# A change to a kernel

A Trainium2 kernel in raw Bass. Each change is traced through the code before it is run; then its result is given, and at the end why.

## The inputs

From the reference program:

~~~python
kernel_name = 'mk_audio_tower_d1_tok_audfeat2048_r4_898000'
~~~

The reference program's inputs, by name, type and shape:

~~~text
x: float32 [64, 750, 1]
L0_tok_W: float32 [512, 128]
L0_tok_b: float32 [512]
L0_attn_Wq: float32 [512, 2048]
L0_attn_bq: float32 [2048]
L0_attn_Wk: float32 [512, 2048]
L0_attn_bk: float32 [2048]
L0_attn_Wv: float32 [512, 2048]
L0_attn_bv: float32 [2048]
L0_attn_Wo: float32 [2048, 512]
L0_attn_bo: float32 [512]
L0_ffn_gate_w: float32 [2816, 512]
L0_ffn_down_w: float32 [512, 1408]
L0_ffn_gate_norm_w: float32 [512]
L0_ffn_down_norm_w: float32 [1408]
~~~

## The kernel

This version passes the check below. Parts that the changes do not touch are left out, as marked.

~~~python
from contextlib import ExitStack
import numpy as np
import concourse.bass as bass
from concourse import mybir
F32 = mybir.dt.float32
F32R = mybir.dt.float32r
BF16 = mybir.dt.bfloat16
ALU = mybir.AluOpType
ACT = mybir.ActivationFunctionType
AX = mybir.AxisListType
P = 128
B, SEQ = 64, 750
PATCH = 128
HOP = PATCH // 2
T = (SEQ - PATCH) // HOP + 1
N = B * T
NT = N // P
D = 512
KT = D // P
H = 16
DH = 128
PAIRS = H // 2
INTER = 1408
FT = INTER // P
EPS = 1e-5
SCALE = float(np.float32(1.0) / np.sqrt(np.float32(DH)))
MAGIC = 12582912.0
MASKED = -1.0e30
UNIT = 1024
GATE_UNITS = FT
DOWN_UNITS = (FT + 1) // 2
HALF_B = B // 2
GROUPS = (12, 10, 10)
GROUP_OFF = (0, 12, 22)
ROWS = tuple(T * g for g in GROUPS)
PACKED = (0, ROWS[0], ROWS[0] + ROWS[1])
R = ROWS[0]
HALF_N = T * HALF_B
TH = N // 2
STEP = ("s0", "s1", "fold_k", "s2", "s3", "fold_v", "t0", "t1", "turn", "t2", "t3", "bias_v",
        "o0", "o1", "k0", "o2", "o3", "k1", "k2", "k3", "v0", "v1", "v2", "w0", "w1", "w2")
BANK = {use: n % 3 for n, use in enumerate(STEP)}
QSTEP = ("turn_q", "fold_q", "q0", "q1", "q2", "q3")
QBANK = {use: n % 3 for n, use in enumerate(QSTEP)}
UNITS_FROM = 2
# ... lines 46 to 53 left out
def build(nc, x, tok_w, tok_b, wq, bq, wk, bk, wv, bv, wo, bo, gate_w, down_w, gate_g, down_g, mask, ident, out):
    with ExitStack() as ctx:
        def sb(name, shape, dt=F32):
            return ctx.enter_context(nc.sbuf_tensor(name, shape, dt))
        def sem(name):
            return ctx.enter_context(nc.semaphore(name))
        acc = ctx.enter_context(nc.psum_tensor("acc", [P, NT, D], F32))
        ring = ctx.enter_context(nc.psum_tensor("ring", [P, 3, 512], F32))
# ... lines 62 to 65 left out
        ones = sb("ones", [P, P])
        neg_half = sb("neg_half", [P, NT])
        bias_cols = sb("bias_cols", [P, 3 * H])
        pair_bias = sb("pair_bias", [P, 2, 2])
        tok_b_all = sb("tok_b_all", [P, D])
        res_b_all = sb("res_b_all", [P, D])
        centred = sb("centred", [P, KT, P + 2])
        stats = sb("stats", [P, NT, 6])
        moments = sb("moments", [P, NT, 2])
        var_eps = sb("var_eps", [P, NT])
        rstd = sb("rstd", [P, NT])
# ... lines 77 to 114 left out
        w_deq = sb("w_deq", [P, 2])
# ... lines 116 to 127 left out
        def in_queries(cols, dt=F32):
            words = cols if dt == F32 else cols // 2
            v = queries[:, taken[0]:taken[0] + words]
            taken[0] += words
            return v if dt == F32 else v.bitcast(dt)
        h2 = in_queries(NT * D).rearrange("p (t d) -> p t d", d=D)
        y_ln = in_queries(NT * D).rearrange("p (t d) -> p t d", d=D)
        result = y_ln
        q_in = in_queries(NT * D, BF16).rearrange("p (t d) -> p t d", d=D)
        q_in_t = in_queries(2 * D, BF16).rearrange("p (s d) -> p s d", d=D)
        sig = in_queries(2 * D).rearrange("p (s d) -> p s d", d=D)
        upper = gate_raw[:, :, :].rearrange("p u n -> p (u n)")[:, GATE_UNITS * UNIT // 2:]
        hid = upper[:, 0:2 * INTER].rearrange("p (s n) -> p s n", n=INTER)
        hid_q = upper[:, 2 * INTER:3 * INTER].bitcast(BF16).rearrange("p (s n) -> p s n", n=INTER)
        hid_t = upper[:, 3 * INTER:4 * INTER].bitcast(BF16).rearrange("p (s n) -> p s n", n=INTER)
        norms = wkv_sb[:, :, :, :].rearrange("p a k n -> p (a k n)")
        gate_g_all, down_g_all = norms[:, 0:D], norms[:, D:D + INTER]
        stats2 = sb("stats2", [P, NT, 6])
        moments2 = sb("moments2", [P, NT, 2])
        c_in = {n: sb(f"in_{n}", [P, NT]) for n in ("var", "rstd", "sq", "ms", "rms", "amax", "clip", "inv", "scale", "deq")}
        c_hid = {n: sb(f"hid_{n}", [P, NT]) for n in ("sq", "ms", "rms", "amax", "clip", "inv", "scale", "deq")}
        ld_x, ld_id, ld_tokw, ld_tokb, ld_mask, ld_bias, ld_rows = (sem(f"ld_{n}") for n in (
            "x", "id", "tokw", "tokb", "mask", "bias", "rows"))
        ld_wq = [sem(f"ld_wq{n}") for n in range(2)]
        ld_wk, ld_wv, ld_wo = (sem(f"ld_{n}") for n in ("wk", "wv", "wo"))
        ld_gate, ld_down, st_out = sem("ld_gate"), sem("ld_down"), sem("st_out")
        ring_clear, const_sb, neg_half_sb, row_sum_set, wdeq_sb, deq_sb = (
            sem(n) for n in ("ring_clear", "const_sb", "neg_half_sb", "row_sum_set", "wdeq_sb", "deq_sb"))
        w_turned, pt_turned, tok_mean, emb_ready, emb_opened, bias_turned, scaled_turned, rstd_spread, rstd_turned = (
            sem(n) for n in ("w_turned", "pt_turned", "tok_mean", "emb_ready", "emb_opened", "bias_turned", "scaled_turned",
                             "rstd_spread", "rstd_turned"))
        wt_emb_sb, pt_raw_sb, centred_sb, h_emb_sb, stats_sb, moments_sb, var_sb, rstd_sb = (
            sem(n) for n in ("wt_emb_sb", "pt_raw_sb", "centred_sb", "h_emb_sb", "stats_sb", "moments_sb",
                             "var_sb", "rstd_sb"))
        scaled_sb, diag_sb, pt_hi_sb, pt_lo_sb, rstd_all_sb, rstd_group_sb, bias_sb, id16_sb, mask_sb, resb_sb = (
            sem(n) for n in ("scaled_sb", "diag_sb", "pt_hi_sb", "pt_lo_sb", "rstd_all_sb", "rstd_group_sb",
                             "bias_sb", "id16_sb", "mask_sb", "resb_sb"))
        foldq_ready, foldq_sb, turnq_ready, aqhi_sb, aqlo_sb, q_ready, q_biased, q_sb = (sem(n) for n in (
            "foldq_ready", "foldq_sb", "turnq_ready", "aqhi_sb", "aqlo_sb", "q_ready", "q_biased", "q_sb"))
        s_ready, max_sb, exp_sb, inv_sb, probs_sb, t_ready, t_sb = (sem(n) for n in (
# ... lines 168 to 174 left out
        abs_sb, abs_two_sb, sums_ready, mean_sb, clip_sb, wscale_sb, scaled_w, tern_sb, wt_ready, wt_sb = (
            sem(n) for n in ("abs_sb", "abs_two_sb", "sums_ready", "mean_sb", "clip_sb", "wscale_sb",
                             "scaled_w", "tern_sb", "wt_ready", "wt_sb"))
        h2_sb, chain, in_var_sb, in_rstd_sb, y_sb, in_sq_sb, in_ms_sb, in_rms_sb, in_v_sb, q_in_sb = (
            sem(n) for n in ("h2_sb", "chain", "in_var_sb", "in_rstd_sb", "y_sb", "in_sq_sb", "in_ms_sb",
                             "in_rms_sb", "in_v_sb", "q_in_sb"))
        qt_ready, qt_sb, glu_ready, sig_sb, gated_sb, hid_sb, hid_sq_sb, hid_g_sb = (sem(n) for n in (
            "qt_ready", "qt_sb", "glu_ready", "sig_sb", "gated_sb", "hid_sb", "hid_sq_sb", "hid_g_sb"))
        hid_ms_sb, hid_rms_sb, hid_v_sb, hid_q_sb, ht_ready, ht_sb, down_ready, result_sb = (sem(n) for n in (
            "hid_ms_sb", "hid_rms_sb", "hid_v_sb", "hid_q_sb", "ht_ready", "ht_sb", "down_ready", "result_sb"))
        rstd_packed_sb, ptg_sb, ld_norms, acc_final = (sem(n) for n in ("rstd_packed_sb", "ptg_sb", "ld_norms", "acc_final"))
        def tb(ap, b0, nb):
            return ap.rearrange("p (t b) -> p t b", b=B)[:, :, b0:b0 + nb]
# ... lines 188 to 191 left out
        def chunk(i, n):
            return bass.ds(i * 2 * DH, 2 * DH) if not isinstance(i, int) else slice(i * 2 * DH, (i + 1) * 2 * DH)
# ... lines 194 to 199 left out
        def _(sp):
# ... lines 201 to 206 left out
            with nc.allow_non_contiguous_dma(reason="512 words of the embedding's bias, one per partition"):
                sp.dma_start(tok_wb[:, :, P:P + 1], tok_b.rearrange("(k p a) -> p k a", p=P, a=1)).then_inc(ld_tokw, 16)
            sp.dma_start(tok_b_all[:, :], tok_b.rearrange("(a d) -> a d", a=1).to_broadcast([P, D])).then_inc(ld_tokb, 16)
            wq_v = wq.rearrange("(k p) n -> p k n", p=P)
            wk_v = wk.rearrange("(k p) n -> p k n", p=P)
# ... lines 212 to 214 left out
                sp.dma_start(wq_sb[:, n, :, :], wq_v[:, :, chunk(n, 2)]).then_inc(ld_wq[n], 16)
            for n, bias in enumerate((bq, bk, bv)):
                sp.dma_start(bias_rows[n * H:(n + 1) * H, :], bias.rearrange("(h d) -> h d", d=DH)).then_inc(ld_bias, 16)
            sp.dma_start(mask32[:, :], mask).then_inc(ld_mask, 16)
            with sp.Fori(1, PAIRS // 2) as i:
                for n in range(2):
                    sp.wait_ge(foldq_ready, 2 * i + (n - 1))
                    sp.dma_start(wq_sb[:, n, :, :], wq_v[:, :, chunk(2 * i + n, 2)]).then_inc(ld_wq[n], 16)
            sp.dma_start(wk_sb[:, :, :], wk_v[:, :, chunk(0, 2)]).then_inc(ld_wk, 16)
            sp.dma_start(wv_sb[:, :, :], wv_v[:, :, chunk(0, 2)]).then_inc(ld_wv, 16)
            sp.dma_start(wo_sb[:, :, :], wo_v[:, 0:2, :]).then_inc(ld_wo, 16)
            sp.dma_start(res_b_all[:, :], bo.rearrange("(a d) -> a d", a=1).to_broadcast([P, D])).then_inc(ld_rows, 16)
            for u in range(0, GATE_UNITS):
                sp.dma_start(gate_raw[:, u, :].rearrange("p (r n) -> p r n", n=D),
                             gate_w.rearrange("(r u p) n -> p u r n", p=P, r=2)[:, u, :, :]).then_inc(ld_gate, 16)
# ... lines 230 to 252 left out
        def _(pe):
            read = {bank: (ring_clear, 1) for bank in range(3)}
            def take(bank, then_read):
                pe.wait_ge(*read[bank])
                read[bank] = then_read
                return ring[:, bank, :]
# ... lines 259 to 294 left out
            for t in range(NT):
                pe.matmul(acc[:, t, :], pt_raw[:, t * P:(t + 1) * P], w_t, start=True, stop=False)\
                    .then_inc(emb_opened, 1)
            pe.wait_ge(scaled_sb, NT)
            for bank, tiles in ((2, range(4)), (0, range(4, NT))):
                r = take(bank, (pt_lo_sb, 1 if bank == 2 else 2))
                for t in tiles:
                    m = pe.transpose(r[:, (t % 4) * P:(t % 4 + 1) * P], scaled[:, t, :], id32[:, :])
                m.then_inc(scaled_turned, 1)
            pe.wait_ge(diag_sb, NT)
            for bank, tiles in ((1, range(4)), (2, range(4, NT))):
                r = take(bank, (rstd_all_sb, bank))
# ... lines 307 to 441 left out
            def step(i, first=False, last=False):
                left = [] if first else [(h, t) for h in range(2) for t in range(NT)]
                def projections(k):
                    for _ in range(min(k, len(left))):
                        m = project(i - 1, *left.pop(0))
                        if not left:
                            m.then_inc(proj_done, 1)
                scores(i, 0)
                projections(1)
                scores(i, 1)
                projections(1)
                if not last:
                    fold_k(i + 1)
                scores(i, 2)
                projections(1)
                scores(i, 3)
                projections(1)
                if not last:
                    fold_v(i + 1)
                projections(1)
                turn_probs(i, 0)
                projections(1)
                turn_probs(i, 1)
                if not last:
                    turn_folds(i + 1)
                projections(1)
                turn_probs(i, 2)
                projections(1)
                turn_probs(i, 3)
                if not last:
                    spread_bias_v(i + 1)
                projections(2)
                weigh(i, 0)
                weigh(i, 1)
                if not last:
                    keys(i + 1, 0)
                weigh(i, 2)
                weigh(i, 3)
                if not last:
                    for n in range(1, 4):
                        keys(i + 1, n)
                    for n in range(3):
                        values(i + 1, n)
# ... lines 485 to 522 left out
            def turn_input(t):
                pe.wait_ge(q_in_sb, t + 1)
                take(0, (qt_sb, t + 1))
                for k in range(KT):
                    m = pe.transpose(ring16[:, 0, k * P:(k + 1) * P], q_in[:, t, k * P:(k + 1) * P], id16[:, :])
                m.then_inc(qt_ready, 1)
            def gate_up(t, c):
                n = 3 * t + c
                if n >= 2:
                    pe.wait_ge(hid_sb, n - 1)
                else:
                    pe.wait_ge(h2_sb, NT)
                if c == 0:
                    pe.wait_ge(qt_sb, t + 1)
                tiles = min(4, FT - 4 * c)
                for r in range(2):
                    dst = acc[:, 2 * (n % 2) + r, 0:tiles * P].rearrange("p (u n) -> p u n", n=P)
                    for k in range(KT):
                        m = pe.matmul(dst, q_in_t[:, t % 2, k * P:(k + 1) * P], gate_v[:, 4 * c:4 * c + tiles, k, r, :],
                                      start=(k == 0), stop=(k == KT - 1))
                    m.then_inc(glu_ready, 1)
            def turn_hidden(t):
                pe.wait_ge(hid_q_sb, t + 1)
                for bank, tiles in ((1, range(8)), (2, range(8, FT))):
                    take(bank, (ht_sb, 2 * t + bank))
                    for f in tiles:
                        m = pe.transpose(ring16[:, bank, f % 8 * P:(f % 8 + 1) * P],
                                         hid_q[:, t % 2, f * P:(f + 1) * P], id16[:, :])
                    m.then_inc(ht_ready, 1)
            def down(t):
                pe.wait_ge(ht_sb, 2 * t + 2)
                if t > 0:
                    pe.wait_ge(result_sb, t)
                for f in range(FT):
                    m = pe.matmul(acc[:, 4, :], hid_t[:, t % 2, f * P:(f + 1) * P], down_t[:, f * D:(f + 1) * D],
                                  start=(f == 0), stop=(f == FT - 1))
                m.then_inc(down_ready, 1)
            pe.wait_ge(wt_sb, turned + 2)
            turn_input(0)
            for t in range(NT):
                for c in range(3):
                    gate_up(t, c)
                if t + 1 < NT:
                    turn_input(t + 1)
                if t > 0:
                    turn_hidden(t - 1)
                    down(t - 1)
            turn_hidden(NT - 1)
            down(NT - 1)
        @block.scalar
        def _(act):
            def copy(dst, src, scale=1.0, bias=0.0):
                return act.activation(dst, src, ACT.Copy, scale=scale, bias=bias)
            for bank, cols in ((1, slice(0, 4 * P)), (2, slice(4 * P, N))):
                act.wait_ge(pt_turned, bank)
                copy(pt_raw[:, cols], ring[:, bank, 0:cols.stop - cols.start]).then_inc(pt_raw_sb, 1)
            act.wait_ge(bias_turned, 1)
            for n in range(3):
# ... lines 581 to 653 left out
            def step(i, last=False):
                exponentials(i, 0)
                exponentials(i, 1)
                if not last:
                    keep_fold(i + 1, 0)
                exponentials(i, 2)
                exponentials(i, 3)
                if not last:
                    keep_fold(i + 1, 1)
                keep_turned_probs(i, 0)
                keep_turned_probs(i, 1)
                if not last:
                    keep_turned(i + 1)
                keep_turned_probs(i, 2)
                keep_turned_probs(i, 3)
                if not last:
                    keep_bias_v(i + 1)
                keep_weighted(i, 0)
                keep_weighted(i, 1)
                if not last:
                    keep_keys(i + 1, 0)
                keep_weighted(i, 2)
                keep_weighted(i, 3)
                if not last:
                    for n in range(1, 4):
                        keep_keys(i + 1, n)
            def scale_gate(u):
                copy(gate_raw[:, span(u, 1), :], gate_raw[:, span(u, 1), :], scale=w_scale[:, 0:1], bias=MAGIC)\
                    .then_inc(scaled_w, 1)
            def scale_down(u, width=UNIT):
                unit = down_raw[:, span(u * UNIT, width)]
                copy(unit, unit, scale=w_scale[:, 1:2], bias=MAGIC).then_inc(scaled_w, 1)
# ... lines 686 to 703 left out
            scale_gate(GATE_UNITS - 1)
            scale_down(DOWN_UNITS - 1, UNIT // 2)
            step(PAIRS - 1, last=True)
            for t in range(NT):
                act.wait_ge(y_sb, t + 1)
                act.activation(q_in[:, t, :], y_ln[:, t, :], ACT.Square, accum_out=c_in["sq"][:, t:t + 1])\
                    .then_inc(in_sq_sb, 1)
            for t in range(NT):
                act.wait_ge(in_v_sb, t + 1)
                copy(q_in[:, t, :], y_ln[:, t, :], bias=-MAGIC).then_inc(q_in_sb, 1)
            def gates(t):
                for c in range(3):
                    n, w = 3 * t + c, min(4, FT - 4 * c) * P
                    act.wait_ge(glu_ready, 2 * n + 1)
                    if n >= 2:
                        act.wait_ge(gated_sb, n - 1)
                        act.wait_ge(hid_sb, n - 1)
                    act.activation(sig[:, n % 2, 0:w], acc[:, 2 * (n % 2), 0:w], ACT.Sigmoid,
                                   scale=c_in["deq"][:, t:t + 1]).then_inc(sig_sb, 1)
                act.wait_ge(hid_sb, 3 * t + 3)
                if t >= 2:
                    act.wait_ge(ht_ready, 2 * t - 2)
                act.activation(hid_q[:, t % 2, :], hid[:, t % 2, :], ACT.Square, accum_out=c_hid["sq"][:, t:t + 1])\
                    .then_inc(hid_sq_sb, 1)
            def round_hidden(t):
                act.wait_ge(hid_v_sb, t + 1)
                copy(hid_q[:, t % 2, :], hid[:, t % 2, :], bias=-MAGIC).then_inc(hid_q_sb, 1)
            act.wait_ge(deq_sb, 1)
            for t in range(NT):
                gates(t)
                if t > 0:
                    round_hidden(t - 1)
            round_hidden(NT - 1)
        @block.gpsimd
        def _(pool):
            pool.memset(ones[:, :], 1.0).then_inc(const_sb, 1)
            pool.memset(mean_w[:, :], 1.0 / D).then_inc(const_sb, 1)
            pool.memset(neg_half[:, :], -0.5).then_inc(neg_half_sb, 1)
            pool.wait_ge(neg_half_sb, 1)
            pool.wait_ge(var_sb, 1)
            pool.tensor_tensor(rstd[:, :], var_eps[:, :], neg_half[:, :], ALU.pow).then_inc(rstd_sb, 1)
            for part, (dst, src) in enumerate(((ptg_hi, pt_hi), (ptg_lo, pt_lo))):
                pool.wait_ge((pt_hi_sb, pt_lo_sb)[part], 2)
                for half in range(2):
                    for g, nb in enumerate(GROUPS):
                        pool.tensor_copy(dst[:, packed(half, g)].rearrange("p (t b) -> p t b", b=nb),
                                         tb(src[:, :], group_b0(half, g), nb)).then_inc(ptg_sb, 1)
            def take_queries(i):
                src = queries[:, span(i * 2 * N, 2 * N)].rearrange("p (h t b) -> p h t b", h=2, b=B)
                for half in range(2):
                    for g, nb in enumerate(GROUPS):
                        b0 = group_b0(half, g)
                        pool.tensor_copy(q_pair[:, :, packed(half, g)].rearrange("p h (t b) -> p h t b", b=nb),
                                         src[:, :, :, b0:b0 + nb]).then_inc(qpair_sb, 1)
            def take_biases(i):
                for n, col in enumerate((H + 2 * i + 2, 2 * H + 2 * i)):
                    pool.tensor_copy(pair_bias[:, n, :], bias_cols[:, span(col, 2)]).then_inc(pairb_sb, 1)
            def split_wo(i):
                pool.tensor_copy(wo_hi[:, :, :], wo_sb[:, :, :]).then_inc(wohi_sb, 1)
                pool.wait_ge(wohi_sb, i + 1)
                pool.tensor_tensor(wo_lo[:, :, :], wo_sb[:, :, :], wo_hi[:, :, :].bitcast(F32), ALU.subtract)\
                    .then_inc(wolo_sb, 1)
            pool.wait_ge(q_sb, 4 * PAIRS)
            take_queries(0)
            take_biases(0)
            pool.wait_ge(ld_wo, 16)
            split_wo(0)
            with pool.Fori(1, PAIRS) as i:
                pool.wait_ge(s_ready, 4 * i)
                take_queries(i)
                pool.wait_ge(proj_done, i)
                pool.wait_ge(ld_wo, 16 * i + 16)
                take_biases(i)
                split_wo(i)
            pool.wait_ge(in_var_sb, 1)
            pool.tensor_tensor(c_in["rstd"][:, :], c_in["var"][:, :], neg_half[:, :], ALU.pow).then_inc(in_rstd_sb, 1)
            pool.wait_ge(in_ms_sb, 1)
            pool.tensor_tensor(c_in["rms"][:, :], c_in["ms"][:, :], neg_half[:, :], ALU.pow).then_inc(in_rms_sb, 1)
            pool.wait_ge(ld_norms, 32)
            for t in range(NT):
                pool.wait_ge(hid_sq_sb, t + 1)
                pool.tensor_tensor(hid[:, t % 2, :], hid[:, t % 2, :], down_g_all, ALU.mult).then_inc(hid_g_sb, 1)
                pool.wait_ge(hid_ms_sb, t + 1)
                pool.tensor_tensor(c_hid["rms"][:, t:t + 1], c_hid["ms"][:, t:t + 1], neg_half[:, 0:1], ALU.pow)\
                    .then_inc(hid_rms_sb, 1)
        @block.vector
        def _(dve):
            done = [0]
            def linked(ins):
                done[0] += 1
                ins.then_inc(chain, 1)
                dve.wait_ge(chain, done[0])
            linked(dve.memset(tok_wb[:, :, P + 1:P + 2], 0.0))
            dve.memset(row_sum[:, :, :], 1.0).then_inc(row_sum_set, 1)
# ... lines 798 to 889 left out
            def step(i, last=False):
                maxima(i, 0)
                maxima(i, 1)
                normalise(i, 0)
                maxima(i, 2)
                normalise(i, 1)
                maxima(i, 3)
                normalise(i, 2)
                normalise(i, 3)
                if not last:
                    turned_rest(i + 1)
                weighted_rest(i, 0)
                weighted_rest(i, 1)
                if not last:
                    finish_keys(i + 1, 0)
                weighted_rest(i, 2)
                weighted_rest(i, 3)
                if not last:
                    for n in range(1, 4):
                        finish_keys(i + 1, n)
                    for n in range(3):
                        finish_values(i + 1, n)
# ... lines 912 to 920 left out
            def keep_turned_unit(n, dst, count, cols=UNIT):
                dve.wait_ge(wt_ready, count)
                dve.tensor_scalar(dst, ring16[:, BANK[f"w{n}"], 0:cols], -1.0, None, ALU.max).then_inc(wt_sb, 1)
# ... lines 924 to 935 left out
                finish_keys(0, n)
            for n in range(3):
                finish_values(0, n)
            dve.wait_ge(ld_rows, 16)
            dve.tensor_tensor(res_b_all[:, :], res_b_all[:, :], tok_b_all[:, :], ALU.add).then_inc(resb_sb, 1)
            dve.wait_ge(ld_gate, 16 * GATE_UNITS)
            dve.wait_ge(row_sum_set, 1)
            step(0)
            for n in range(4):
# ... lines 945 to 970 left out
            step(PAIRS - 1, last=True)
            keep_turned_unit(0, gate_t[:, (GATE_UNITS - 1) * UNIT:GATE_UNITS * UNIT], c + 1)
            keep_turned_unit(2, down_t[:, (DOWN_UNITS - 1) * UNIT:FT * D], c + 2, cols=UNIT // 2)
            dve.wait_ge(resb_sb, 1)
            for t in range(NT):
                dve.wait_ge(acc_final, t + 1)
                dve.tensor_tensor(h2[:, t, :], acc[:, t, :], res_b_all[:, :], ALU.add).then_inc(h2_sb, 1)
            for t in range(NT):
                dve.wait_ge(h2_sb, t + 1)
                linked(dve.bn_stats(stats2[:, t, :], h2[:, t, :]))
            for t in range(NT):
                linked(dve.bn_aggr(moments2[:, t, :], stats2[:, t, :]))
            dve.tensor_scalar(c_in["var"][:, :], moments2[:, :, 1], EPS, None, ALU.add).then_inc(in_var_sb, 1)
            dve.wait_ge(in_rstd_sb, 1)
            for t in range(NT):
                dve.tensor_scalar(y_ln[:, t, :], h2[:, t, :], moments2[:, t, 0:1], c_in["rstd"][:, t:t + 1],
                                  ALU.subtract, ALU.mult).then_inc(y_sb, 1)
            dve.wait_ge(in_sq_sb, NT)
            dve.tensor_scalar(c_in["ms"][:, :], c_in["sq"][:, :], 1.0 / D, EPS, ALU.mult, ALU.add).then_inc(in_ms_sb, 1)
            dve.wait_ge(in_rms_sb, 1)
            dve.wait_ge(ld_norms, 32)
            for t in range(NT):
                linked(dve.scalar_tensor_tensor(y_ln[:, t, :], y_ln[:, t, :], c_in["rms"][:, t:t + 1],
                                                gate_g_all, ALU.mult, ALU.mult))
            linked(dve.tensor_reduce(c_in["amax"][:, :], y_ln, AX.X, ALU.max, apply_absolute_value=True))
            linked(dve.tensor_scalar(c_in["clip"][:, :], c_in["amax"][:, :], 1e-5, None, ALU.max))
            linked(dve.reciprocal(c_in["inv"][:, :], c_in["clip"][:, :]))
            linked(dve.tensor_scalar(c_in["scale"][:, :], c_in["inv"][:, :], 127.0, None, ALU.mult))
            for t in range(NT):
                dve.tensor_scalar(y_ln[:, t, :], y_ln[:, t, :], c_in["scale"][:, t:t + 1], MAGIC, ALU.mult, ALU.add)\
                    .then_inc(in_v_sb, 1)
            dve.wait_ge(wdeq_sb, 1)
            dve.tensor_scalar(c_in["deq"][:, :], c_in["clip"][:, :], w_deq[:, 0:1], None, ALU.mult).then_inc(deq_sb, 1)
            def keep_input(t):
                dve.wait_ge(qt_ready, t + 1)
                dve.tensor_scalar(q_in_t[:, t % 2, :], ring16[:, 0, 0:D], 127.0, -128.0, ALU.min, ALU.max)\
                    .then_inc(qt_sb, 1)
            def gated(t):
                deq = c_in["deq"][:, t:t + 1]
                for c in range(3):
                    n, w = 3 * t + c, min(4, FT - 4 * c) * P
                    s = sig[:, n % 2, 0:w]
                    dve.wait_ge(sig_sb, n + 1)
                    dve.scalar_tensor_tensor(s, acc[:, 2 * (n % 2), 0:w], deq, s, ALU.mult, ALU.mult)\
                        .then_inc(gated_sb, 1)
                    dve.wait_ge(gated_sb, n + 1)
                    dve.wait_ge(glu_ready, 2 * n + 2)
                    if t >= 2 and c == 0:
                        dve.wait_ge(hid_q_sb, t - 1)
                    dve.scalar_tensor_tensor(hid[:, t % 2, 512 * c:512 * c + w], acc[:, 2 * (n % 2) + 1, 0:w], deq, s,
                                             ALU.mult, ALU.mult).then_inc(hid_sb, 1)
            def quantise_hidden(t):
                c = {k: v[:, t:t + 1] for k, v in c_hid.items()}
                h = hid[:, t % 2, :]
                dve.wait_ge(hid_sq_sb, t + 1)
                dve.tensor_scalar(c["ms"], c["sq"], 1.0 / INTER, EPS, ALU.mult, ALU.add).then_inc(hid_ms_sb, 1)
                dve.wait_ge(hid_g_sb, t + 1)
                linked(dve.tensor_reduce(c["amax"], h, AX.X, ALU.max, apply_absolute_value=True))
                dve.wait_ge(hid_rms_sb, t + 1)
                linked(dve.tensor_scalar(c["clip"], c["amax"], c["rms"], 1e-5, ALU.mult, ALU.max))
                linked(dve.reciprocal(c["inv"], c["clip"]))
                linked(dve.tensor_scalar(c["scale"], c["inv"], c["rms"], 127.0, ALU.mult, ALU.mult))
                dve.tensor_scalar(h, h, c["scale"], MAGIC, ALU.mult, ALU.add).then_inc(hid_v_sb, 1)
                linked(dve.tensor_scalar(c["deq"], c["clip"], w_deq[:, 1:2], None, ALU.mult))
            def keep_hidden(t):
                for bank, lo, hi in ((1, 0, 8 * P), (2, 8 * P, INTER)):
                    dve.wait_ge(ht_ready, 2 * t + bank)
                    if t >= 2:
                        dve.wait_ge(down_ready, t - 1)
                    dve.tensor_scalar(hid_t[:, t % 2, lo:hi], ring16[:, bank, 0:hi - lo], 127.0, -128.0,
                                      ALU.min, ALU.max).then_inc(ht_sb, 1)
            def finish(t):
                dve.wait_ge(down_ready, t + 1)
                dve.scalar_tensor_tensor(result[:, t, :], acc[:, 4, :], c_hid["deq"][:, t:t + 1], h2[:, t, :],
                                         ALU.mult, ALU.add).then_inc(result_sb, 1)
            keep_input(0)
            for t in range(NT):
                gated(t)
                if t + 1 < NT:
                    keep_input(t + 1)
                quantise_hidden(t)
                if t > 0:
                    keep_hidden(t - 1)
                    finish(t - 1)
            keep_hidden(NT - 1)
            finish(NT - 1)
INPUTS = ("x", "L0_tok_W", "L0_tok_b", "L0_attn_Wq", "L0_attn_bq", "L0_attn_Wk", "L0_attn_bk", "L0_attn_Wv",
          "L0_attn_bv", "L0_attn_Wo", "L0_attn_bo", "L0_ffn_gate_w", "L0_ffn_down_w", "L0_ffn_gate_norm_w",
          "L0_ffn_down_norm_w")
def kernel(**inputs):
# ... lines 1061 to 1066 left out
    args = [nc.dram_tensor(name, a.shape, mybir.dt.from_np(a.dtype), kind="ExternalInput").ap()
            for name, a in arrays.items()]
    out = nc.dram_tensor("out", (B, T, D), F32, kind="ExternalOutput").ap()
# ... lines 1070 to 1072 left out
~~~

## The check

Each version is built for the chip and then run in the instruction-level simulator with its race detector on. The run must end, and the outputs must be finite and agree with the reference within bounds. A version can fail by a data race, a semaphore race, a deadlock, NaN or inf, wrong values, a read of memory that it has not written, or a refusal by the build. The simulator fills memory that was never written with NaN and refuses most reads of bytes that still belong to an earlier tile.

## Change 1, to the kernel above

~~~diff
--- before.py
+++ after.py
@@ -68,7 +68,7 @@
         bias_cols = sb("bias_cols", [P, 3 * H])
         pair_bias = sb("pair_bias", [P, 2, 2])
         tok_b_all = sb("tok_b_all", [P, D])
-        res_b_all = sb("res_b_all", [P, D])
+        res_b = sb("res_b", [2, D])
         centred = sb("centred", [P, KT, P + 2])
         stats = sb("stats", [P, NT, 6])
         moments = sb("moments", [P, NT, 2])
@@ -135,33 +135,33 @@
         result = y_ln
         q_in = in_queries(NT * D, BF16).rearrange("p (t d) -> p t d", d=D)
         q_in_t = in_queries(2 * D, BF16).rearrange("p (s d) -> p s d", d=D)
-        sig = in_queries(2 * D).rearrange("p (s d) -> p s d", d=D)
+        silu = in_queries(2 * D).rearrange("p (s d) -> p s d", d=D)
+        hid_t = in_queries(2 * INTER, BF16).rearrange("p (s n) -> p s n", n=INTER)
         upper = gate_raw[:, :, :].rearrange("p u n -> p (u n)")[:, GATE_UNITS * UNIT // 2:]
-        hid = upper[:, 0:2 * INTER].rearrange("p (s n) -> p s n", n=INTER)
-        hid_q = upper[:, 2 * INTER:3 * INTER].bitcast(BF16).rearrange("p (s n) -> p s n", n=INTER)
-        hid_t = upper[:, 3 * INTER:4 * INTER].bitcast(BF16).rearrange("p (s n) -> p s n", n=INTER)
+        hid = upper[:, 0:3 * INTER].rearrange("p (s n) -> p s n", n=INTER)
+        hid_q = upper[:, 3 * INTER:4 * INTER].bitcast(BF16).rearrange("p (s n) -> p s n", n=INTER)
         norms = wkv_sb[:, :, :, :].rearrange("p a k n -> p (a k n)")
         gate_g_all, down_g_all = norms[:, 0:D], norms[:, D:D + INTER]
         stats2 = sb("stats2", [P, NT, 6])
         moments2 = sb("moments2", [P, NT, 2])
-        c_in = {n: sb(f"in_{n}", [P, NT]) for n in ("var", "rstd", "sq", "ms", "rms", "amax", "clip", "inv", "scale", "deq")}
-        c_hid = {n: sb(f"hid_{n}", [P, NT]) for n in ("sq", "ms", "rms", "amax", "clip", "inv", "scale", "deq")}
+        c_in = {n: sb(f"in_{n}", [P, NT]) for n in ("ms", "norm", "amax", "clip", "inv", "scale", "deq")}
+        c_hid = {n: sb(f"hid_{n}", [P, NT]) for n in ("sq", "ms", "norm", "amax", "clip", "inv", "scale", "deq")}
         ld_x, ld_id, ld_tokw, ld_tokb, ld_mask, ld_bias, ld_rows = (sem(f"ld_{n}") for n in (
             "x", "id", "tokw", "tokb", "mask", "bias", "rows"))
         ld_wq = [sem(f"ld_wq{n}") for n in range(2)]
         ld_wk, ld_wv, ld_wo = (sem(f"ld_{n}") for n in ("wk", "wv", "wo"))
         ld_gate, ld_down, st_out = sem("ld_gate"), sem("ld_down"), sem("st_out")
-        ring_clear, const_sb, neg_half_sb, row_sum_set, wdeq_sb, deq_sb = (
-            sem(n) for n in ("ring_clear", "const_sb", "neg_half_sb", "row_sum_set", "wdeq_sb", "deq_sb"))
+        ring_clear, const_sb, neg_half_sb, row_sum_set, wdeq_sb = (
+            sem(n) for n in ("ring_clear", "const_sb", "neg_half_sb", "row_sum_set", "wdeq_sb"))
         w_turned, pt_turned, tok_mean, emb_ready, emb_opened, bias_turned, scaled_turned, rstd_spread, rstd_turned = (
             sem(n) for n in ("w_turned", "pt_turned", "tok_mean", "emb_ready", "emb_opened", "bias_turned", "scaled_turned",
                              "rstd_spread", "rstd_turned"))
         wt_emb_sb, pt_raw_sb, centred_sb, h_emb_sb, stats_sb, moments_sb, var_sb, rstd_sb = (
             sem(n) for n in ("wt_emb_sb", "pt_raw_sb", "centred_sb", "h_emb_sb", "stats_sb", "moments_sb",
                              "var_sb", "rstd_sb"))
-        scaled_sb, diag_sb, pt_hi_sb, pt_lo_sb, rstd_all_sb, rstd_group_sb, bias_sb, id16_sb, mask_sb, resb_sb = (
+        scaled_sb, diag_sb, pt_hi_sb, pt_lo_sb, rstd_all_sb, rstd_group_sb, bias_sb, id16_sb, mask_sb = (
             sem(n) for n in ("scaled_sb", "diag_sb", "pt_hi_sb", "pt_lo_sb", "rstd_all_sb", "rstd_group_sb",
-                             "bias_sb", "id16_sb", "mask_sb", "resb_sb"))
+                             "bias_sb", "id16_sb", "mask_sb"))
         foldq_ready, foldq_sb, turnq_ready, aqhi_sb, aqlo_sb, q_ready, q_biased, q_sb = (sem(n) for n in (
             "foldq_ready", "foldq_sb", "turnq_ready", "aqhi_sb", "aqlo_sb", "q_ready", "q_biased", "q_sb"))
         s_ready, max_sb, exp_sb, inv_sb, probs_sb, t_ready, t_sb = (sem(n) for n in (
@@ -175,13 +175,13 @@
         abs_sb, abs_two_sb, sums_ready, mean_sb, clip_sb, wscale_sb, scaled_w, tern_sb, wt_ready, wt_sb = (
             sem(n) for n in ("abs_sb", "abs_two_sb", "sums_ready", "mean_sb", "clip_sb", "wscale_sb",
                              "scaled_w", "tern_sb", "wt_ready", "wt_sb"))
-        h2_sb, chain, in_var_sb, in_rstd_sb, y_sb, in_sq_sb, in_ms_sb, in_rms_sb, in_v_sb, q_in_sb = (
-            sem(n) for n in ("h2_sb", "chain", "in_var_sb", "in_rstd_sb", "y_sb", "in_sq_sb", "in_ms_sb",
-                             "in_rms_sb", "in_v_sb", "q_in_sb"))
-        qt_ready, qt_sb, glu_ready, sig_sb, gated_sb, hid_sb, hid_sq_sb, hid_g_sb = (sem(n) for n in (
-            "qt_ready", "qt_sb", "glu_ready", "sig_sb", "gated_sb", "hid_sb", "hid_sq_sb", "hid_g_sb"))
-        hid_ms_sb, hid_rms_sb, hid_v_sb, hid_q_sb, ht_ready, ht_sb, down_ready, result_sb = (sem(n) for n in (
-            "hid_ms_sb", "hid_rms_sb", "hid_v_sb", "hid_q_sb", "ht_ready", "ht_sb", "down_ready", "result_sb"))
+        h2_sb, chain, stats2_sb, in_ms_sb, in_norm_sb, in_scale_sb, in_v_sb, q_in_sb, in_deq_sb = (sem(n) for n in (
+            "h2_sb", "chain", "stats2_sb", "in_ms_sb", "in_norm_sb", "in_scale_sb", "in_v_sb", "q_in_sb", "in_deq_sb"))
+        qt_ready, qt_sb, glu_ready, silu_sb, hid_sb, hid_sq_sb, hid_g_sb = (sem(n) for n in (
+            "qt_ready", "qt_sb", "glu_ready", "silu_sb", "hid_sb", "hid_sq_sb", "hid_g_sb"))
+        hid_ms_sb, hid_norm_sb, hid_scale_sb, hid_v_sb, hid_q_sb, ht_ready, ht_sb, down_ready, result_sb = (
+            sem(n) for n in ("hid_ms_sb", "hid_norm_sb", "hid_scale_sb", "hid_v_sb", "hid_q_sb", "ht_ready",
+                             "ht_sb", "down_ready", "result_sb"))
         rstd_packed_sb, ptg_sb, ld_norms, acc_final = (sem(n) for n in ("rstd_packed_sb", "ptg_sb", "ld_norms", "acc_final"))
         def tb(ap, b0, nb):
             return ap.rearrange("p (t b) -> p t b", b=B)[:, :, b0:b0 + nb]
@@ -215,6 +215,8 @@
                 sp.dma_start(wq_sb[:, n, :, :], wq_v[:, :, chunk(n, 2)]).then_inc(ld_wq[n], 16)
             for n, bias in enumerate((bq, bk, bv)):
                 sp.dma_start(bias_rows[n * H:(n + 1) * H, :], bias.rearrange("(h d) -> h d", d=DH)).then_inc(ld_bias, 16)
+            for n, bias in enumerate((tok_b, bo)):
+                sp.dma_start(res_b[n:n + 1, :], bias.rearrange("(a d) -> a d", a=1)).then_inc(ld_rows, 16)
             sp.dma_start(mask32[:, :], mask).then_inc(ld_mask, 16)
             with sp.Fori(1, PAIRS // 2) as i:
                 for n in range(2):
@@ -223,7 +225,6 @@
             sp.dma_start(wk_sb[:, :, :], wk_v[:, :, chunk(0, 2)]).then_inc(ld_wk, 16)
             sp.dma_start(wv_sb[:, :, :], wv_v[:, :, chunk(0, 2)]).then_inc(ld_wv, 16)
             sp.dma_start(wo_sb[:, :, :], wo_v[:, 0:2, :]).then_inc(ld_wo, 16)
-            sp.dma_start(res_b_all[:, :], bo.rearrange("(a d) -> a d", a=1).to_broadcast([P, D])).then_inc(ld_rows, 16)
             for u in range(0, GATE_UNITS):
                 sp.dma_start(gate_raw[:, u, :].rearrange("p (r n) -> p r n", n=D),
                              gate_w.rearrange("(r u p) n -> p u r n", p=P, r=2)[:, u, :, :]).then_inc(ld_gate, 16)
@@ -295,6 +296,9 @@
             for t in range(NT):
                 pe.matmul(acc[:, t, :], pt_raw[:, t * P:(t + 1) * P], w_t, start=True, stop=False)\
                     .then_inc(emb_opened, 1)
+            pe.wait_ge(ld_rows, 32)
+            for t in range(NT):
+                pe.matmul(acc[:, t, :], ones[0:2, :], res_b[:, :], start=False, stop=False)
             pe.wait_ge(scaled_sb, NT)
             for bank, tiles in ((2, range(4)), (0, range(4, NT))):
                 r = take(bank, (pt_lo_sb, 1 if bank == 2 else 2))
@@ -531,7 +535,8 @@
                 if n >= 2:
                     pe.wait_ge(hid_sb, n - 1)
                 else:
-                    pe.wait_ge(h2_sb, NT)
+                    pe.wait_ge(h2_sb, 2 * n + 2)
+                    pe.wait_ge(stats2_sb, 2 * n + 2)
                 if c == 0:
                     pe.wait_ge(qt_sb, t + 1)
                 tiles = min(4, FT - 4 * c)
@@ -553,6 +558,9 @@
                 pe.wait_ge(ht_sb, 2 * t + 2)
                 if t > 0:
                     pe.wait_ge(result_sb, t)
+                else:
+                    pe.wait_ge(h2_sb, NT)
+                    pe.wait_ge(stats2_sb, NT)
                 for f in range(FT):
                     m = pe.matmul(acc[:, 4, :], hid_t[:, t % 2, f * P:(f + 1) * P], down_t[:, f * D:(f + 1) * D],
                                   start=(f == 0), stop=(f == FT - 1))
@@ -564,11 +572,12 @@
                     gate_up(t, c)
                 if t + 1 < NT:
                     turn_input(t + 1)
-                if t > 0:
-                    turn_hidden(t - 1)
-                    down(t - 1)
-            turn_hidden(NT - 1)
-            down(NT - 1)
+                if t > 1:
+                    turn_hidden(t - 2)
+                    down(t - 2)
+            for t in range(NT - 2, NT):
+                turn_hidden(t)
+                down(t)
         @block.scalar
         def _(act):
             def copy(dst, src, scale=1.0, bias=0.0):
@@ -704,36 +713,48 @@
             scale_gate(GATE_UNITS - 1)
             scale_down(DOWN_UNITS - 1, UNIT // 2)
             step(PAIRS - 1, last=True)
-            for t in range(NT):
-                act.wait_ge(y_sb, t + 1)
-                act.activation(q_in[:, t, :], y_ln[:, t, :], ACT.Square, accum_out=c_in["sq"][:, t:t + 1])\
-                    .then_inc(in_sq_sb, 1)
-            for t in range(NT):
-                act.wait_ge(in_v_sb, t + 1)
-                copy(q_in[:, t, :], y_ln[:, t, :], bias=-MAGIC).then_inc(q_in_sb, 1)
-            def gates(t):
-                for c in range(3):
-                    n, w = 3 * t + c, min(4, FT - 4 * c) * P
-                    act.wait_ge(glu_ready, 2 * n + 1)
-                    if n >= 2:
-                        act.wait_ge(gated_sb, n - 1)
-                        act.wait_ge(hid_sb, n - 1)
-                    act.activation(sig[:, n % 2, 0:w], acc[:, 2 * (n % 2), 0:w], ACT.Sigmoid,
-                                   scale=c_in["deq"][:, t:t + 1]).then_inc(sig_sb, 1)
+            def quantise(dst, values, scale, scaled_sem, rounded_sem, count):
+                copy(values, values, scale=scale, bias=MAGIC).then_inc(scaled_sem, 1)
+                act.wait_ge(scaled_sem, count)
+                copy(dst, values, bias=-MAGIC).then_inc(rounded_sem, 1)
+            def keep_residual(t):
+                act.wait_ge(acc_final, t + 1)
+                copy(h2[:, t, :], acc[:, t, :]).then_inc(h2_sb, 1)
+            def quantise_input(t):
+                act.wait_ge(in_scale_sb, t + 1)
+                quantise(q_in[:, t, :], y_ln[:, t, :], c_in["scale"][:, t:t + 1], in_v_sb, q_in_sb, t + 1)
+            def gates(t, c):
+                n, w = 3 * t + c, min(4, FT - 4 * c) * P
+                if c == 0:
+                    act.wait_ge(in_deq_sb, t + 1)
+                if n >= 2:
+                    act.wait_ge(hid_sb, n - 1)
+                act.wait_ge(glu_ready, 2 * n + 1)
+                act.activation(silu[:, n % 2, 0:w], acc[:, 2 * (n % 2), 0:w], ACT.Silu,
+                               scale=c_in["deq"][:, t:t + 1]).then_inc(silu_sb, 1)
+            def sum_squares(t):
                 act.wait_ge(hid_sb, 3 * t + 3)
                 if t >= 2:
                     act.wait_ge(ht_ready, 2 * t - 2)
-                act.activation(hid_q[:, t % 2, :], hid[:, t % 2, :], ACT.Square, accum_out=c_hid["sq"][:, t:t + 1])\
+                act.activation(hid_q[:, t % 2, :], hid[:, t % 3, :], ACT.Square, accum_out=c_hid["sq"][:, t:t + 1])\
                     .then_inc(hid_sq_sb, 1)
-            def round_hidden(t):
-                act.wait_ge(hid_v_sb, t + 1)
-                copy(hid_q[:, t % 2, :], hid[:, t % 2, :], bias=-MAGIC).then_inc(hid_q_sb, 1)
-            act.wait_ge(deq_sb, 1)
-            for t in range(NT):
-                gates(t)
+            def quantise_hidden(t):
+                act.wait_ge(hid_scale_sb, t + 1)
+                quantise(hid_q[:, t % 2, :], hid[:, t % 3, :], c_hid["scale"][:, t:t + 1], hid_v_sb, hid_q_sb, t + 1)
+            for t in range(NT):
+                keep_residual(t)
+                if t > 1:
+                    quantise_input(t - 2)
+            for t in range(NT):
+                gates(t, 0)
+                gates(t, 1)
                 if t > 0:
-                    round_hidden(t - 1)
-            round_hidden(NT - 1)
+                    quantise_hidden(t - 1)
+                gates(t, 2)
+                if t + 3 < NT:
+                    quantise_input(t + 3)
+                sum_squares(t)
+            quantise_hidden(NT - 1)
         @block.gpsimd
         def _(pool):
             pool.memset(ones[:, :], 1.0).then_inc(const_sb, 1)
@@ -775,17 +796,23 @@
                 pool.wait_ge(ld_wo, 16 * i + 16)
                 take_biases(i)
                 split_wo(i)
-            pool.wait_ge(in_var_sb, 1)
-            pool.tensor_tensor(c_in["rstd"][:, :], c_in["var"][:, :], neg_half[:, :], ALU.pow).then_inc(in_rstd_sb, 1)
-            pool.wait_ge(in_ms_sb, 1)
-            pool.tensor_tensor(c_in["rms"][:, :], c_in["ms"][:, :], neg_half[:, :], ALU.pow).then_inc(in_rms_sb, 1)
+            def inverse_norm(c, n, ms_sem, norm_sem):
+                pool.wait_ge(ms_sem, n + 1)
+                pool.tensor_tensor(c["norm"][:, n:n + 1], c["ms"][:, n:n + 1], neg_half[:, 0:1], ALU.pow)\
+                    .then_inc(norm_sem, 1)
+            def weigh_hidden(t):
+                pool.wait_ge(hid_sq_sb, t + 1)
+                pool.tensor_scalar(c_hid["ms"][:, t:t + 1], c_hid["sq"][:, t:t + 1], 1.0 / INTER, EPS,
+                                   ALU.mult, ALU.add).then_inc(hid_ms_sb, 1)
+                pool.tensor_tensor(hid[:, t % 3, :], hid[:, t % 3, :], down_g_all, ALU.mult).then_inc(hid_g_sb, 1)
+                inverse_norm(c_hid, t, hid_ms_sb, hid_norm_sb)
+            for t in range(3):
+                inverse_norm(c_in, t, in_ms_sb, in_norm_sb)
             pool.wait_ge(ld_norms, 32)
             for t in range(NT):
-                pool.wait_ge(hid_sq_sb, t + 1)
-                pool.tensor_tensor(hid[:, t % 2, :], hid[:, t % 2, :], down_g_all, ALU.mult).then_inc(hid_g_sb, 1)
-                pool.wait_ge(hid_ms_sb, t + 1)
-                pool.tensor_tensor(c_hid["rms"][:, t:t + 1], c_hid["ms"][:, t:t + 1], neg_half[:, 0:1], ALU.pow)\
-                    .then_inc(hid_rms_sb, 1)
+                if t + 3 < NT:
+                    inverse_norm(c_in, t + 3, in_ms_sb, in_norm_sb)
+                weigh_hidden(t)
         @block.vector
         def _(dve):
             done = [0]
@@ -936,8 +963,6 @@
                 finish_keys(0, n)
             for n in range(3):
                 finish_values(0, n)
-            dve.wait_ge(ld_rows, 16)
-            dve.tensor_tensor(res_b_all[:, :], res_b_all[:, :], tok_b_all[:, :], ALU.add).then_inc(resb_sb, 1)
             dve.wait_ge(ld_gate, 16 * GATE_UNITS)
             dve.wait_ge(row_sum_set, 1)
             step(0)
@@ -971,67 +996,46 @@
             step(PAIRS - 1, last=True)
             keep_turned_unit(0, gate_t[:, (GATE_UNITS - 1) * UNIT:GATE_UNITS * UNIT], c + 1)
             keep_turned_unit(2, down_t[:, (DOWN_UNITS - 1) * UNIT:FT * D], c + 2, cols=UNIT // 2)
-            dve.wait_ge(resb_sb, 1)
-            for t in range(NT):
+            def input_stats(t):
                 dve.wait_ge(acc_final, t + 1)
-                dve.tensor_tensor(h2[:, t, :], acc[:, t, :], res_b_all[:, :], ALU.add).then_inc(h2_sb, 1)
-            for t in range(NT):
+                linked(dve.bn_stats(stats2[:, t, :], acc[:, t, :]))
+                dve.bn_aggr(moments2[:, t, :], stats2[:, t, :]).then_inc(stats2_sb, 1)
+                dve.wait_ge(stats2_sb, t + 1)
+                dve.tensor_scalar(c_in["ms"][:, t:t + 1], moments2[:, t, 1:2], 1.0 + EPS, EPS * EPS,
+                                  ALU.mult, ALU.add).then_inc(in_ms_sb, 1)
+            def scales(c, t, w, scale_sem, norm_sem):
+                col = {k: v[:, t:t + 1] for k, v in c.items()}
+                dve.wait_ge(norm_sem, t + 1)
+                linked(dve.tensor_scalar(col["clip"], col["amax"], col["norm"], 1e-5, ALU.mult, ALU.max))
+                linked(dve.reciprocal(col["inv"], col["clip"]))
+                dve.tensor_scalar(col["scale"], col["inv"], col["norm"], 127.0, ALU.mult, ALU.mult)\
+                    .then_inc(scale_sem, 1)
+                return dve.tensor_scalar(col["deq"], col["clip"], w_deq[:, w:w + 1], None, ALU.mult)
+            def input_scale(t):
                 dve.wait_ge(h2_sb, t + 1)
-                linked(dve.bn_stats(stats2[:, t, :], h2[:, t, :]))
-            for t in range(NT):
-                linked(dve.bn_aggr(moments2[:, t, :], stats2[:, t, :]))
-            dve.tensor_scalar(c_in["var"][:, :], moments2[:, :, 1], EPS, None, ALU.add).then_inc(in_var_sb, 1)
-            dve.wait_ge(in_rstd_sb, 1)
-            for t in range(NT):
-                dve.tensor_scalar(y_ln[:, t, :], h2[:, t, :], moments2[:, t, 0:1], c_in["rstd"][:, t:t + 1],
-                                  ALU.subtract, ALU.mult).then_inc(y_sb, 1)
-            dve.wait_ge(in_sq_sb, NT)
-            dve.tensor_scalar(c_in["ms"][:, :], c_in["sq"][:, :], 1.0 / D, EPS, ALU.mult, ALU.add).then_inc(in_ms_sb, 1)
-            dve.wait_ge(in_rms_sb, 1)
-            dve.wait_ge(ld_norms, 32)
-            for t in range(NT):
-                linked(dve.scalar_tensor_tensor(y_ln[:, t, :], y_ln[:, t, :], c_in["rms"][:, t:t + 1],
-                                                gate_g_all, ALU.mult, ALU.mult))
-            linked(dve.tensor_reduce(c_in["amax"][:, :], y_ln, AX.X, ALU.max, apply_absolute_value=True))
-            linked(dve.tensor_scalar(c_in["clip"][:, :], c_in["amax"][:, :], 1e-5, None, ALU.max))
-            linked(dve.reciprocal(c_in["inv"][:, :], c_in["clip"][:, :]))
-            linked(dve.tensor_scalar(c_in["scale"][:, :], c_in["inv"][:, :], 127.0, None, ALU.mult))
-            for t in range(NT):
-                dve.tensor_scalar(y_ln[:, t, :], y_ln[:, t, :], c_in["scale"][:, t:t + 1], MAGIC, ALU.mult, ALU.add)\
-                    .then_inc(in_v_sb, 1)
-            dve.wait_ge(wdeq_sb, 1)
-            dve.tensor_scalar(c_in["deq"][:, :], c_in["clip"][:, :], w_deq[:, 0:1], None, ALU.mult).then_inc(deq_sb, 1)
+                linked(dve.scalar_tensor_tensor(y_ln[:, t, :], h2[:, t, :], moments2[:, t, 0:1], gate_g_all,
+                                                ALU.subtract, ALU.mult))
+                linked(dve.tensor_reduce(c_in["amax"][:, t:t + 1], y_ln[:, t, :], AX.X, ALU.max,
+                                         apply_absolute_value=True))
+                scales(c_in, t, 0, in_scale_sb, in_norm_sb).then_inc(in_deq_sb, 1)
             def keep_input(t):
                 dve.wait_ge(qt_ready, t + 1)
                 dve.tensor_scalar(q_in_t[:, t % 2, :], ring16[:, 0, 0:D], 127.0, -128.0, ALU.min, ALU.max)\
                     .then_inc(qt_sb, 1)
-            def gated(t):
-                deq = c_in["deq"][:, t:t + 1]
-                for c in range(3):
-                    n, w = 3 * t + c, min(4, FT - 4 * c) * P
-                    s = sig[:, n % 2, 0:w]
-                    dve.wait_ge(sig_sb, n + 1)
-                    dve.scalar_tensor_tensor(s, acc[:, 2 * (n % 2), 0:w], deq, s, ALU.mult, ALU.mult)\
-                        .then_inc(gated_sb, 1)
-                    dve.wait_ge(gated_sb, n + 1)
-                    dve.wait_ge(glu_ready, 2 * n + 2)
-                    if t >= 2 and c == 0:
-                        dve.wait_ge(hid_q_sb, t - 1)
-                    dve.scalar_tensor_tensor(hid[:, t % 2, 512 * c:512 * c + w], acc[:, 2 * (n % 2) + 1, 0:w], deq, s,
-                                             ALU.mult, ALU.mult).then_inc(hid_sb, 1)
-            def quantise_hidden(t):
-                c = {k: v[:, t:t + 1] for k, v in c_hid.items()}
-                h = hid[:, t % 2, :]
-                dve.wait_ge(hid_sq_sb, t + 1)
-                dve.tensor_scalar(c["ms"], c["sq"], 1.0 / INTER, EPS, ALU.mult, ALU.add).then_inc(hid_ms_sb, 1)
+            def gated(t, c):
+                n, w = 3 * t + c, min(4, FT - 4 * c) * P
+                dve.wait_ge(silu_sb, n + 1)
+                dve.wait_ge(glu_ready, 2 * n + 2)
+                if t >= 3 and c == 0:
+                    dve.wait_ge(hid_q_sb, t - 2)
+                dve.scalar_tensor_tensor(hid[:, t % 3, 512 * c:512 * c + w], acc[:, 2 * (n % 2) + 1, 0:w],
+                                         c_in["deq"][:, t:t + 1], silu[:, n % 2, 0:w], ALU.mult, ALU.mult)\
+                    .then_inc(hid_sb, 1)
+            def hidden_scale(t):
                 dve.wait_ge(hid_g_sb, t + 1)
-                linked(dve.tensor_reduce(c["amax"], h, AX.X, ALU.max, apply_absolute_value=True))
-                dve.wait_ge(hid_rms_sb, t + 1)
-                linked(dve.tensor_scalar(c["clip"], c["amax"], c["rms"], 1e-5, ALU.mult, ALU.max))
-                linked(dve.reciprocal(c["inv"], c["clip"]))
-                linked(dve.tensor_scalar(c["scale"], c["inv"], c["rms"], 127.0, ALU.mult, ALU.mult))
-                dve.tensor_scalar(h, h, c["scale"], MAGIC, ALU.mult, ALU.add).then_inc(hid_v_sb, 1)
-                linked(dve.tensor_scalar(c["deq"], c["clip"], w_deq[:, 1:2], None, ALU.mult))
+                linked(dve.tensor_reduce(c_hid["amax"][:, t:t + 1], hid[:, t % 3, :], AX.X, ALU.max,
+                                         apply_absolute_value=True))
+                linked(scales(c_hid, t, 1, hid_scale_sb, hid_norm_sb))
             def keep_hidden(t):
                 for bank, lo, hi in ((1, 0, 8 * P), (2, 8 * P, INTER)):
                     dve.wait_ge(ht_ready, 2 * t + bank)
@@ -1043,15 +1047,33 @@
                 dve.wait_ge(down_ready, t + 1)
                 dve.scalar_tensor_tensor(result[:, t, :], acc[:, 4, :], c_hid["deq"][:, t:t + 1], h2[:, t, :],
                                          ALU.mult, ALU.add).then_inc(result_sb, 1)
+            dve.wait_ge(wdeq_sb, 1)
+            dve.wait_ge(ld_norms, 32)
+            input_stats(0)
+            input_stats(1)
+            input_scale(0)
+            input_stats(2)
+            input_scale(1)
+            input_stats(3)
+            input_stats(4)
             keep_input(0)
-            for t in range(NT):
-                gated(t)
+            input_scale(2)
+            for t in range(NT):
+                gated(t, 0)
+                if t + 3 < NT:
+                    input_scale(t + 3)
+                gated(t, 1)
+                if t > 0:
+                    hidden_scale(t - 1)
+                gated(t, 2)
                 if t + 1 < NT:
                     keep_input(t + 1)
-                quantise_hidden(t)
-                if t > 0:
-                    keep_hidden(t - 1)
-                    finish(t - 1)
+                if t > 1:
+                    keep_hidden(t - 2)
+                    finish(t - 2)
+            keep_hidden(NT - 2)
+            hidden_scale(NT - 1)
+            finish(NT - 2)
             keep_hidden(NT - 1)
             finish(NT - 1)
 INPUTS = ("x", "L0_tok_W", "L0_tok_b", "L0_attn_Wq", "L0_attn_bq", "L0_attn_Wk", "L0_attn_bk", "L0_attn_Wv",
~~~

### Trace

1. Hunks, in order (T = 10, N = 640, NT = 5, FT = 11).
- `res_b_all` [P, D] becomes `res_b` [2, D].
- `silu` replaces `sig`; `hid_t` moves into `queries`; `hid` gets 3 slots; `hid_q` moves to `3*INTER:4*INTER` of `upper`; `c_in` and `c_hid` keys change.
- Semaphores are renamed; `stats2_sb`, `in_deq_sb` and the scale and norm ones are added; `resb_sb`, `deq_sb`, `gated_sb` go.
- SP: two row loads into `res_b` on `ld_rows`; the broadcast load of `bo` goes.
- PE: K = 2 bias matmuls into `acc[:, t, :]`; `gate_up` waits per tile on `h2_sb` and `stats2_sb`; `down(0)` waits for NT of both; `turn_hidden` and `down` lag by 2.
- ACT: `keep_residual` reads `acc[:, t, :]`; quantising, Silu and squares.
- POOL: per-tile `pow`, `weigh_hidden`.
- DVE: `input_stats` reads `acc[:, t, :]`; per-tile scales; new order.

2. Space and layout. `take_queries` reads `queries` up to PAIRS·2·N = 10240 words. Taken: 2560 + 2560 + 1280 + 512 + 1024 + 1408 = 9344 words, which fits. `upper` holds 11·1024/2 = 5632 words; `hid` 4224 plus `hid_q` 1408 is exactly 5632. `res_b` shrinks. `hid_t` is first written in `keep_hidden(0)`, long after the last `take_queries`.

3. Bias matmuls. `pe.wait_ge(ld_rows, 32)` is the full count of both loads, so `res_b` is landed. `ones[0:2, :]` is [2, 128] and `res_b` is [2, 512], both from partition 0, fp32. They add `tok_b + bo` to a group opened by `start=True`, one bank per t. Is `ones` ordered before this read? POOL's memset increments `const_sb`; any PE wait on it lies in lines 259 to 294 or later, which are left out. This stays open. `project` and the producer of `acc_final` are also left out.

4. The two readers of `acc[:, t, :]`. `acc` is [P, 5, 512] fp32, so each t is one 2 KiB bank over all four quadrants.
- ACT: `act.wait_ge(acc_final, t + 1)` then `copy(h2[:, t, :], acc[:, t, :]).then_inc(h2_sb, 1)`.
- DVE: `dve.wait_ge(acc_final, t + 1)` then `linked(dve.bn_stats(stats2[:, t, :], acc[:, t, :]))`.

Does anything put one read after the other? DVE's order is `input_stats(0)`, `input_stats(1)`, `input_scale(0)`, `input_stats(2)`, `input_scale(1)`, `input_stats(3)`, `input_stats(4)`.
- t = 0, 1: before these DVE has waited only on `wdeq_sb`, `ld_norms`, `acc_final` and its own counters. ACT's `keep_residual(0)` and `(1)` wait on `acc_final` alone. Both engines are released by the same count.
- t = 2: DVE knows `h2_sb` ≥ 1 only, and ACT's copy of bank 2 comes before its first `in_scale_sb` wait.
- t = 3: ACT has waited `in_scale_sb` ≥ 1, which DVE raises before `input_stats(2)`; DVE knows `h2_sb` ≥ 2. Neither covers bank 3.
- t = 4: ACT knows `in_scale_sb` ≥ 2, raised before `input_stats(3)`; DVE still knows `h2_sb` ≥ 2.

ACT never waits on `stats2_sb`, and `input_stats` never waits on `h2_sb`. The Trainium skill, "PSUM — Partial Sum Buffer", states that two engines on the same bank and quadrant at once collide, a ScalarE read against a VectorE read included, and that the readers then mostly get wrong data. In the earlier code the only reader was `dve.tensor_tensor(h2[:, t, :], acc[:, t, :], res_b_all[:, :], ALU.add)`, and `bn_stats` read `h2` in SBUF. All five banks now have two unordered readers on different engines: a bank conflict.

5. PE overwriting `acc`. `gate_up` n = 0 writes banks 0 and 1 after `h2_sb` ≥ 2 and `stats2_sb` ≥ 2; n = 1 writes banks 2 and 3 after counts of 4. `down(0)` writes bank 4 after counts of 5. For n ≥ 2, `hid_sb` ≥ n − 1 follows `gated` n − 2, which followed `silu_sb` ≥ n − 1, so both banks are free. In `gates` ACT reads the even bank and DVE the odd one; those do not meet.

6. Deadlock, by hand.
- Start: `keep_residual(0..2)`; `quantise_input(0)` needs `in_scale_sb` 1 from `input_scale(0)`, which needs `h2_sb` 1 and `in_norm_sb` 1 from POOL after `in_ms_sb` 1. All are available. `quantise_input(2)` needs `input_scale(2)`, behind `keep_input(0)`, which needs `qt_ready` 1 and hence `q_in_sb` 1, already raised.
- t = 0: `gates(0,0)` needs `glu_ready` 1, from PE after `qt_sb` 1. `input_scale(3)` needs `in_norm_sb` 4; POOL issues it before `weigh_hidden(0)`. `quantise_input(3)` follows.
- t = 1: `input_scale(4)` needs `in_norm_sb` 5, behind `weigh_hidden(0)`, which needs `sum_squares(0)` and `hid_sb` 3, met at t = 0. `hidden_scale(0)` then frees `quantise_hidden(0)`.
- t = 2: `sum_squares(2)` needs `ht_ready` 2 from `turn_hidden(0)`; PE reaches it after `gate_up(2,2)` and `turn_input(3)`, needing `q_in_sb` 4 and `hid_q_sb` 1, both raised.
- End: `sum_squares(4)` needs `ht_ready` 6 from `turn_hidden(2)`; `keep_hidden(3)` needs `ht_ready` 8, after `hid_q_sb` 4 from `quantise_hidden(3)`; `hidden_scale(4)` follows `weigh_hidden(4)`.
Every wait is reachable.

7. SBUF slots.
- `hid[t % 3]`: `gated(3,0)` waits `hid_q_sb` ≥ 1, the last read of slot 0; `gated(4,0)` waits ≥ 2.
- `hid_q[t % 2]`: `sum_squares(t)` waits for the transposes of t − 2; `quantise_hidden(t)` follows `hid_sq_sb` through POOL and `hid_scale_sb`.
- `silu[n % 2]`: `hid_sb` ≥ n − 1 frees it.
- `result` aliases `y_ln`: `finish(0)` follows `down(0)`, which follows `q_in_sb` ≥ 4; later tiles are covered through `qt_ready`.
- `c_in["deq"]`: DVE's read in `gated` follows `silu_sb`, which follows `in_deq_sb`. `c_hid["deq"]` is `linked`.
- `moments2` is waited on through `stats2_sb`.
- The in-place `copy(values, values, ...)` is followed by `act.wait_ge(scaled_sem, count)` before the second read.
- `q_in_t[(t+1) % 2]`: `gated(t, 2)` has seen `glu_ready` past tile t − 1.

8. Values. Layer norm gives mean square var/(var + ε); the product of both norms is ((var + ε)(var/(var + ε) + ε))^−½ = (var(1 + ε) + ε²)^−½, matching `1.0 + EPS, EPS * EPS`. `clip` = max(amax·norm, 1e-5) and `scale` = 127·norm/clip agree with the earlier form. Silu(deq·g) equals deq·g·sigmoid(deq·g). `Silu` is a listed activation, and POOL's new operands are all in SBUF.

9. Weighing. The bank conflict of step 4 stands on printed lines, exists on every schedule as a missing order, and is first met at t = 0 as soon as `acc_final` reaches 1. The `ones` question would also be a data race but rests on unprinted lines. No deadlock, space or value fault was found. The expected outcome is a refusal by the race detector for ACT's `copy` and DVE's `bn_stats` reading the same `acc` bank.

Verdict before the run: it fails with a data race (chance of passing: 14 in 100).

### Result

The version failed with a data race.

~~~text
PsumBankConflict: PSUM bank conflict (core 0): Activation READ(acc) and the earlier DVE READ(acc) both use PSUM bank 0, partitions 0-31, and nothing orders them: the earlier instruction is DVE instruction #409 and engine Activation is only synchronized with DVE instructions through #406.
Prior Instruction I-3155 : DVE BNStats wait:S[acc_final]>=1 out=[dt.float32@stats2_set:[[30, 128], [1, 6]]] in=[dt.float32@acc_set:[[2560, 128], [1, 512]]]  update:S[chain]++1
Current Instruction I-2279 : ACT Activation wait:S[acc_final]>=1 out=[dt.float32@queries_set:[[10240, 128], [1, 512]]] in=[dt.float32@acc_set:[[2560, 128], [1, 512]], 0, 1, 0] func=ActivationFunctionType.Copy  update:S[h2_sb]++1
~~~

## Trying a fix

Step 4 found this fault. The message's DVE `BNStats` is `input_stats(0)`, and its Activation `Copy` is `keep_residual(0)`, both released by `acc_final>=1` on bank 0; Activation is synchronized with DVE only through #406, short of #409. Banks 1 to 4 share the slip, so the order belongs in `input_stats`.

~~~diff
--- before.py
+++ after.py
@@ -999,4 +999,5 @@
             def input_stats(t):
                 dve.wait_ge(acc_final, t + 1)
+                dve.wait_ge(h2_sb, t + 1)
                 linked(dve.bn_stats(stats2[:, t, :], acc[:, t, :]))
                 dve.bn_aggr(moments2[:, t, :], stats2[:, t, :]).then_inc(stats2_sb, 1)
~~~

Each `bn_stats` now follows the ACT copy of its own bank, for all five tiles. The new waits close no cycle: `keep_residual(2)` precedes `quantise_input(0)`, `keep_residual(3)` precedes `quantise_input(1)`, and `keep_residual(4)` precedes `quantise_input(2)`, whose scale follows `input_stats(4)`. PE still waits for both readers. What remains is a later fault that the first one hid, in the reordered feed-forward part or in left-out lines; none was found by hand. Chance of passing: 84 in 100.

The patched version passed the check.

The run confirms that no bank conflict, deadlock or wrong value remains in the simulator; the patched version was not run on a chip. The patch cures the fault and keeps the change. It gives up an overlap: `bn_stats` of tile 3 now waits for `keep_residual(3)`, which ACT runs behind `quantise_input(0)`. The `h2_sb` wait in `input_scale` and the `acc_final` wait in `input_stats` now look redundant.

## Why change 1 failed

The deciding rule is in the Trainium skill, "PSUM — Partial Sum Buffer": two engines on one bank and quadrant at once collide, read against read included. The earlier kernel had one reader there, `dve.tensor_tensor(h2[:, t, :], acc[:, t, :], res_b_all[:, :], ALU.add)`. By that page a chip would be harmed whenever the two reads overlap: `PSUM_COLLISION` and mostly wrong data for the readers.

The trace in hindsight. Step 4 decided it, and the deciding points of that step hold. Its list of what DVE had waited on before tiles 0 and 1 is too short: `keep_turned_unit`, printed just before, also waits on `wt_ready`, but the message shows that nothing orders the two reads of bank 0 all the same. Step 2's "`res_b` shrinks" holds for the shape only: a [2, D] tile still reserves its D fp32 words on all 128 partitions, as `res_b_all` did, so it frees no space. Steps 3 and 9 rested on left-out lines for the order of `ones` before the bias matmuls, and for the producer of `acc_final`. The patched version keeps the bias matmuls on `ones[0:2, :]` and passed, so the simulator found no race there; that settles nothing about the chip. The first run stopped at bank 0, so the conflicts on banks 1 to 4 were never reported; the patched version orders all five banks.

To carry over. When a change lets two of TensorE, ScalarE and VectorE access the same PSUM bank and quadrant, two reads included, check that waits, direct or through other engines, start one access only after the other has completed. A shared wait on the producer's semaphore does not order the two readers.
